# A change to a kernel

A Trainium2 kernel in Tile for eight cores. Each change is traced through the code before it is run; then its result is given, and at the end why.

## The inputs

From the reference program:

~~~python
kernel_name = 'mk_prb_d1_jaxref_r8_91c94c'
~~~

The reference program's inputs, by name, type and shape, before any split over the cores:

~~~text
L0_attn_x: bfloat16 [8, 512, 128]
L0_attn_Wq: bfloat16 [128, 512]
L0_attn_Wk: bfloat16 [128, 512]
L0_attn_Wv: bfloat16 [128, 512]
L0_attn_Wa: bfloat16 [128, 512]
L0_attn_ba: bfloat16 [512]
L0_attn_Wo: bfloat16 [512, 128]
L0_attn_gamma: bfloat16 [128]
L0_attn_beta: bfloat16 [128]
L0_ffn_Wqkv: bfloat16 [6, 128, 3072]
L0_ffn_q_scale: bfloat16 [6, 64]
L0_ffn_k_scale: bfloat16 [6, 64]
L0_ffn_Wo: bfloat16 [6, 1024, 128]
L0_ffn_ln_g: bfloat16 [6, 128]
L0_ffn_ln_b: bfloat16 [6, 128]
L0_ffn_W1: bfloat16 [6, 128, 682]
L0_ffn_b1: bfloat16 [6, 682]
L0_ffn_W2: bfloat16 [6, 341, 128]
L0_ffn_b2: bfloat16 [6, 128]
~~~

## The kernel

This version passes the check below.

~~~python
import numpy as np
import ml_dtypes
from concourse import mybir
import concourse.bass as bass
F32 = mybir.dt.float32
BF = mybir.dt.bfloat16
ALU = mybir.AluOpType
ACT = mybir.ActivationFunctionType
AX = mybir.AxisListType
NEG = -1e30
NL = 6
ACTB = 2
FOFF = 400
C = 256
bf = ml_dtypes.bfloat16
def input_shard_spec():
    return {"L0_attn_x": (("core_a", "core_b", "hbm"), None, None)}
def _consts():
    P = np.arange(128)
    cols = {}
    parts = []
    n = 0
    def put(name, arr):
        nonlocal n
        a = np.zeros((128, arr.shape[1]), np.float32)
        a[: arr.shape[0]] = arr
        cols[name] = (n, arr.shape[1])
        parts.append(a)
        n += arr.shape[1]
    put("ident", np.eye(128))
    put("cen", np.eye(128) - 1.0 / 128)
    put("mean", np.full((128, 128), 1.0 / 128))
    nq = np.zeros((128, 4, 128))
    for p in P:
        for g in range(4):
            nq[p, g, 4 * g + p // 32] = 1
    put("nq", nq.reshape(128, 512))
    sel = np.zeros((16, 4, 128))
    for g in range(4):
        for a in range(4):
            sel[4 * g + a, g, 32 * a : 32 * a + 32] = 1
    put("sel", sel.reshape(16, 512))
    i4 = np.zeros((33, 128))
    for w in range(4):
        i4[:32, 32 * w : 32 * w + 32] = np.eye(32)
    i4[32, :32] = 1
    put("i4", i4)
    i = np.arange(32)[:, None]
    j = np.arange(64)[None, :]
    band = np.where((i <= j) & (j <= i + 32), 0.0, NEG)
    m1 = np.zeros((33, 2, 64))
    m1[:32, 0] = band
    m1[:32, 1] = band
    m1[32, 0, :32] = NEG
    put("m1", m1.reshape(33, 128))
    put("m1z", m1[:32].reshape(32, 128))
    half = np.arange(0, 64, 2).astype(np.float64)
    inv = 1.0 / 10000.0 ** (half / 64)
    t = np.arange(512)
    ang = t[None, :] * inv[:, None]
    sc = ((half + 25.6) / 89.6)[:, None] ** ((t - 256) / 16.0)[None, :]
    cs, sn = np.cos(ang), np.sin(ang)
    base = np.stack([cs * sc, sn * sc, cs / sc, sn / sc], 1)
    put("base", np.tile(base, (4, 1, 1)).reshape(128, 2048))
    tt = np.arange(128)
    M = np.zeros((128, 9, 128))
    T0, T1 = tt[:, None], tt[None, :]
    for li, h in enumerate([1, 2, 4, 8, 16, 32, 64]):
        same = (T0 // h) == (T1 // h)
        odd = ((T1 // h) % 2) == 1
        M[:, li] = same & np.where(odd, T0 <= T1, T0 > T1)
    M[:, 7] = T0 <= T1
    M[:, 8] = T0 > T1
    put("M", M.reshape(128, 1152))
    mk = np.zeros((128, 6, 32))
    s = np.arange(32)[:, None]
    u = np.arange(32)[None, :]
    for li, h in enumerate([0, 1, 2, 4, 8, 16]):
        m = (s == u) if h == 0 else (((s // h) % 2 == 0) & (u // h == s // h + 1))
        mk[:, li] = np.tile(m, (4, 1))
    put("mk", mk.reshape(128, 192))
    nk = np.zeros((128, 128))
    nk[:64, :64] = 1
    nk[64:, 64:] = 1
    put("nk", nk)
    o1 = np.zeros((128, 256))
    o1[0] = 1
    put("ones", o1)
    return np.concatenate(parts, 1).astype(bf), cols
def kernel(tc, ins, outs):
    nc = tc.nc
    V, S, G, T = nc.vector, nc.scalar, nc.gpsimd, nc.tensor
    out = outs[0]
    carr, cc = _consts()
    cdram = nc.inline_tensor(carr, name="kconsts")
    idf = nc.inline_tensor(np.eye(128, dtype=np.float32), name="kident")
    x_in = ins["L0_attn_x"]
    pools = [
        tc.sbuf_pool(name="cst", bufs=1),
        tc.sbuf_pool(name="wt", bufs=1),
        tc.sbuf_pool(name="wk", bufs=2),
        tc.sbuf_pool(name="gl", bufs=1),
        tc.psum_pool(name="ps", bufs=1),
    ]
    cst, wt, wk, gl, pp = [p.__enter__() for p in pools]
    ptag = ["p"]
    def sm(name, dt=F32):
        if name == "s1":
            return pp.tile([128, 512], F32, name=name, tag="s", bufs=2)
        return pp.tile([128, 512 if dt == F32 else 1024], dt, name=name, tag=ptag[0], bufs=(4 if ptag[0] == "p" else 2))
    mm = T.matmul
    ncol = carr.shape[1]
    c0, c1, c2 = cc["nq"][0], cc["base"][0], cc["M"][0]
    Wq, Wo_, W1_, W2_, B1_ = (ins["L0_ffn_" + k] for k in ("Wqkv", "Wo", "W1", "W2", "b1"))
    xtok = cst.tile([128, 4, 128], BF, name="xtok")
    call = cst.tile([128, ncol], BF, name="call")
    qks = cst.tile([12, 64], BF, name="qks")
    vecs = cst.tile([56, 128], BF, name="vecs")
    G.memset(vecs[:], 0.0)
    wqkv, wqk, wo, w1, w2 = [], [], [], [], []
    def load_qk(l):
        a = wt.tile([128, 2048], BF, name="wst", tag="wst", bufs=1)
        nc.sync.dma_start(out=a[:], in_=Wq[l][:, 0:2048])
        return a
    def load_layer(l, a, first=False):
        qk = wt.tile([128, 8, 2, 4, 32], BF, name="wqk", tag="wqk", bufs=2)
        for s_ in range(2):
            src = a[:, 1024 * s_ : 1024 * s_ + 1024].rearrange("c (g a x d) -> c x g a d", g=4, a=4, x=2)
            for x in range(2):
                dst = qk[:, 4 * s_ : 4 * s_ + 4, x]
                if not first:
                    G.tensor_copy(dst, src[:, x])
                elif x == 0:
                    V.tensor_copy(dst, src[:, x])
                else:
                    G.tensor_copy(dst, src[:, x])
        av = wt.tile([128, 1024], BF, name="wvv", tag="wvv", bufs=2)
        nc.sync.dma_start(out=av[:], in_=Wq[l][:, 2048:3072])
        o = wt.tile([128, 8, 128], BF, name="wo", tag="wo", bufs=2)
        nc.sync.dma_start(out=o[:], in_=Wo_[l].rearrange("(k p) c -> p k c", p=128))
        u = wt.tile([128, 2, 384], BF, name="w1", tag="w1", bufs=2)
        G.memset(u[:, :, 341:384], 0.0)
        nc.sync.dma_start(out=u[:, :, 0:341], in_=W1_[l].rearrange("c (x n) -> c x n", x=2))
        d = wt.tile([128, 3, 128], BF, name="w2", tag="w2", bufs=2)
        G.memset(d[64:128, 2, :], 0.0)
        nc.sync.dma_start(out=d[:, 0:2, :], in_=W2_[l][0:256].rearrange("(k p) c -> p k c", p=128))
        nc.sync.dma_start(out=d[0:85, 2, :], in_=W2_[l][256:341])
        wqk.append(qk)
        wqkv.append(av)
        wo.append(o)
        w1.append(u)
        w2.append(d)
    nc.sync.dma_start(out=xtok[:], in_=x_in[0].rearrange("(a p) c -> p a c", p=128))
    nc.scalar.dma_start(out=call[:, 0:c0], in_=cdram[:, 0:c0])
    a0 = load_qk(0)
    nc.scalar.dma_start(out=qks[0:6, :], in_=ins["L0_ffn_q_scale"][:, :])
    nc.scalar.dma_start(out=qks[6:12, :], in_=ins["L0_ffn_k_scale"][:, :])
    nc.scalar.dma_start(out=call[:, c1:c2], in_=cdram[:, c1:c2])
    nc.sync.dma_start(out=call[:, c0:c1], in_=cdram[:, c0:c1])
    def load_vecs():
        nc.sync.dma_start(out=vecs[0:6, :], in_=ins["L0_ffn_ln_g"][:, :])
        nc.sync.dma_start(out=vecs[6:12, :], in_=ins["L0_ffn_ln_b"][:, :])
        nc.sync.dma_start(out=vecs[12:18, :], in_=ins["L0_ffn_b2"][:, :])
        nc.sync.dma_start(out=vecs[18:19, :], in_=ins["L0_attn_gamma"][:].unsqueeze(0))
        nc.sync.dma_start(out=vecs[19:20, :], in_=ins["L0_attn_beta"][:].unsqueeze(0))
        for x in range(2):
            r0 = 20 + 18 * x
            nc.sync.dma_start(out=vecs[r0 : r0 + 12, :], in_=B1_[:, 341 * x : 341 * x + 256].rearrange("l (m p) -> l m p", p=128))
            nc.sync.dma_start(out=vecs[r0 + 12 : r0 + 18, 0:85], in_=B1_[:, 341 * x + 256 : 341 * x + 341])
    gW = {}
    ba = cst.tile([128, 512], BF, name="ba")
    gWo = wt.tile([128, 4, 128], BF, name="gWo")
    identf = cst.tile([128, 128], F32, name="identf")
    for k in ("Wq", "Wk", "Wv", "Wa"):
        gW[k] = wt.tile([128, 512], BF, name="g" + k)
    def late_loads():
        for k in ("Wq", "Wk", "Wv", "Wa"):
            nc.sync.dma_start(out=gW[k][:], in_=ins["L0_attn_" + k][:, :])
        nc.sync.dma_start(out=gWo[:], in_=ins["L0_attn_Wo"][:].rearrange("(k p) c -> p k c", p=128))
        G.memset(ba[:], 0.0)
        nc.sync.dma_start(out=ba[0:1, :], in_=ins["L0_attn_ba"][:].unsqueeze(0))
        nc.sync.dma_start(out=call[:, c2:ncol], in_=cdram[:, c2:ncol])
        nc.sync.dma_start(out=identf[:], in_=idf[:, :])
    def K(name, rows=128):
        o, w = cc[name]
        return call[0:rows, o : o + w]
    ident, cenM, meanM = K("ident"), K("cen"), K("mean")
    nq = K("nq").rearrange("p (g m) -> p g m", g=4)
    sel = K("sel").rearrange("p (g m) -> p g m", g=4)
    i4 = K("i4")
    m1 = K("m1").rearrange("p (t j) -> p t j", t=2)
    m1z = K("m1z").rearrange("p (t j) -> p t j", t=2)
    base = K("base").rearrange("p (s t) -> p s t", s=4)
    Mx = K("M").rearrange("p (l t) -> p l t", l=9)
    mk = K("mk").rearrange("p (l t) -> p l t", l=6)
    nk = K("nk")
    ones = K("ones")
    eps = cst.tile([128, 1], F32, name="eps")
    G.memset(eps[:], 1e-5)
    one1 = cst.tile([128, 1], F32, name="one1")
    G.memset(one1[:], 1.0)
    vws = []
    for c in range(2):
        vw = cst.tile([128, 8, 512], BF, name=f"vw{c}")
        if c == 0:
            G.memset(vw[0:32, 0, :], 0.0)
            G.memset(vw[64:96, 0, :], 0.0)
        vws.append(vw)
    S.preload_act_table_set("natural_log_exp_and_others")
    last = [None]
    nosync = mybir.DependencyInfo(mybir.DependencyClass.NoSync, mybir.DependencyReason.DATA)
    def act(*a, **k):
        ins_ = S.activation(*a, **k)
        if last[0] is not None:
            tc.add_manual_dep(ins_.ins, last[0].ins.name, nosync, reason="act set")
        since.append(ins_)
        return ins_
    since = []
    def act_gelu(parts):
        before = list(since)
        with tc.high_priority(offset=5000):
            gs = [act(o, i_, ACT.Gelu, bias=b_) for o, i_, b_ in parts]
        with tc.high_priority(offset=5000):
            p_ = S.preload_act_table_set("natural_log_exp_and_others")
        for g_ in gs:
            tc.add_manual_dep(p_.ins, g_.ins.name, nosync, reason="act set")
        last[0] = p_
        since.clear()
    def ln_core(src, n, o32, nm):
        cen = sm("cen_" + nm)
        mm(cen[:, 0:n], cenM, src, start=True, stop=True)
        sq = wk.tile([128, n], BF, name="lnsq", tag=f"lnsq{n}", bufs=(1 if n > 256 else 2))
        S.activation(sq[:], cen[:, 0:n], ACT.Square)
        va = cen[:, 256 : 256 + n]
        mm(va, meanM, sq[:], start=True, stop=True)
        lv = wk.tile([128, n], F32, name="lnlv", tag=f"lnlv{n}", bufs=(1 if n > 256 else 2))
        act(lv[:], va, ACT.Ln, bias=eps[:])
        rs = wk.tile([128, n], F32, name="lnrs", tag=f"lnrs{n}", bufs=(1 if n > 256 else 2))
        act(rs[:], lv[:], ACT.Exp, scale=-0.5)
        V.tensor_mul(o32, cen[:, 0:n], rs[:])
    xp = sm("xp", BF)
    for a in range(4):
        T.transpose(xp[:, 128 * a : 128 * a + 128], xtok[:, a, :], ident)
    xT = cst.tile([128, 512], BF, name="xT")
    V.tensor_copy(xT[:], xp[:, 0:512])
    load_layer(0, a0, True)
    load_vecs()
    xn = cst.tile([128, 512], F32, name="xn")
    for c in range(2):
        ln_core(xT[:, C * c : C * c + C], C, xn[:, C * c : C * c + C], "x0")
    pq = sm("pq")
    qkr = cst.tile([12, 2, 4, 32], BF, name="qkr")
    V.tensor_copy(qkr[:], qks[:].rearrange("l (x d) -> l x d", x=2).unsqueeze(2).to_broadcast([12, 2, 4, 32]))
    for x in range(2):
        mm(pq[:, 12 * x : 12 * x + 12], qkr[:, x].rearrange("l a d -> l (a d)"), ident[0:12, 0:12], start=True, stop=True)
    qkv_s = cst.tile([128, 2, 12], F32, name="qkv_s")
    V.tensor_copy(qkv_s[:], pq[:, 0:24].rearrange("p (x l) -> p x l", x=2))
    nqs = cst.tile([128, 2, 12], F32, name="nqs")
    V.tensor_scalar(nqs[:], qkv_s[:], -1.0, None, op0=ALU.mult)
    def tables(l):
        tabs = []
        for s in range(2):
            tb = wk.tile([128, 2, 2, 512], BF, name=f"tab{s}", tag=f"tab{s}", bufs=1)
            ci = 6 * s + l
            for x in range(2):
                V.tensor_scalar(tb[:, 0, x, :], base[:, 2 * s, :], qkv_s[:, x, ci : ci + 1], None, op0=ALU.mult)
                src = (qkv_s if x == 0 else nqs)[:, x, ci : ci + 1]
                V.tensor_scalar(tb[:, 1, x, :], base[:, 2 * s + 1, :], src, None, op0=ALU.mult)
            tabs.append(tb)
        return tabs
    def first_xs(c):
        xs = wk.tile([128, 290], BF, name="xs", tag=f"xs{c}")
        src = xn[:, C * c : C * c + C]
        V.tensor_copy(xs[0:64, 32 : 32 + C], src[0:64])
        V.tensor_copy(xs[64:128, 33 : 33 + C], src[64:128])
        return xs
    def halo_xs(c, xs, prev):
        if c == 0:
            G.memset(xs[:, 0:33], 0.0) if False else None
            G.memset(xs[:, 0:32], 0.0)
            G.memset(xs[64:128, 32:33], 0.0)
        else:
            G.tensor_copy(xs[:, 0:32], prev[:, 256:288])
            G.tensor_copy(xs[64:128, 32:33], prev[64:128, 288:289])
    def attn(l, c, xs, xres, res):
        cur = xs[:, 32 : 32 + C]
        tsl = slice(C * c, C * c + C)
        Rq = wk.tile([128, 4, 2, C], BF, name="Rq", tag=f"Rq{c}", bufs=1)
        Rk = wk.tile([128, 4, 2, 32 + C], BF, name="Rk", tag=f"Rk{c}", bufs=1)
        hist["Rk", l, c] = Rk
        if c == 0:
            G.memset(Rk[:, :, :, 0:32], 0.0)
        else:
            G.tensor_copy(Rk[:, :, :, 0:32], hist["Rk", l, 0][:, :, :, C : C + 32])
        def proj(s, gg, raw):
            for g2 in range(2):
                g = 2 * gg + g2
                pb = sm("qkp")
                wv = wqk[l][:, 4 * s + g].rearrange("c x a d -> c x (a d)")
                for x in range(2):
                    mm(pb[:, C * x : C * x + C], wv[:, x], cur, start=True, stop=True)
                S.activation(raw[:, g].rearrange("p x t -> p (x t)"), pb[:], ACT.Copy)
        def rot(s, gg, raw, dst, eng):
            gsl = slice(2 * gg, 2 * gg + 2)
            tb = tabd[l][s]
            t1 = wk.tile([128, 2, 2, C], BF, name="t1", tag="t1", bufs=3)
            V.tensor_mul(t1[:], raw[:, gsl], tb[:, 0, :, tsl].unsqueeze(1).to_broadcast([128, 2, 2, C]))
            uu = wk.tile([128, 2, 2, C], BF, name="uu", tag="uu", bufs=3)
            eng.tensor_mul(uu[:], raw[:, gsl], tb[:, 1, :, tsl].unsqueeze(1).to_broadcast([128, 2, 2, C]))
            V.tensor_add(dst[:, gsl, 0], t1[:, :, 0], uu[:, :, 1])
            V.tensor_add(dst[:, gsl, 1], t1[:, :, 1], uu[:, :, 0])
        def norm(s, np_):
            nn = wk.tile([128, C], F32, name="nn", tag=f"nn{c}", bufs=1)
            V.tensor_scalar(nn[:], np_[:, 0:C], 1e-24, None, op0=ALU.max)
            act(nn[:], nn[:], ACT.Ln)
            rr = wk.tile([128, C], BF, name="rr", tag=f"rr{s}{c}", bufs=1)
            act(rr[:], nn[:], ACT.Exp, scale=-0.5)
            return rr
        def bcmul(rr, gg, dst):
            gsl = slice(2 * gg, 2 * gg + 2)
            bc = wk.tile([128, 2, C], BF, name="bc", tag="bc", bufs=2)
            bp = sm("bcp")
            for g2 in range(2):
                mm(bp[:, C * g2 : C * g2 + C], sel[:, 2 * gg + g2, :], rr[:], start=True, stop=True)
            S.activation(bc[:].rearrange("p g t -> p (g t)"), bp[:], ACT.Copy)
            V.tensor_mul(dst[:, gsl], dst[:, gsl], bc[:].unsqueeze(2).to_broadcast([128, 2, 2, C]))
        def squares(s, gg, raw, np_, eng):
            sq = wk.tile([128, 2, 2, C], BF, name=f"sq{s}", tag=f"sq{s}", bufs=2)
            eng.tensor_mul(sq[:], raw[:, 2 * gg : 2 * gg + 2], raw[:, 2 * gg : 2 * gg + 2])
            for g2 in range(2):
                g = 2 * gg + g2
                for x in range(2):
                    mm(np_[:, 0:C], nq[:, g, :], sq[:, g2, x, :], start=(g == 0 and x == 0), stop=(g == 3 and x == 1))
        Kd = Rk[:, :, :, 32:]
        rq = wk.tile([128, 4, 2, C], BF, name="raw0", tag=f"raw0{c}", bufs=1)
        rk = wk.tile([128, 4, 2, C], BF, name="raw1", tag=f"raw1{c}", bufs=1)
        for gg in range(2):
            proj(0, gg, rq)
        npq = sm("npq")
        yield 1.6
        for gg in range(2):
            proj(1, gg, rk)
            squares(0, gg, rq, npq, G)
        yield 2.0
        if c == 0:
            tabd[l] = tables(l)
        npk = sm("npk")
        for gg in range(2):
            squares(1, gg, rk, npk, V)
            rot(0, gg, rq, Rq[:], V)
            yield 2.0
        rrk = norm(1, npk)
        for gg in range(2):
            rot(1, gg, rk, Kd, V)
            yield 2.0
        rrq = norm(0, npq)
        vt_ = wk.tile([128, 2, 1024], BF, name="vtok", tag=f"vtok{c}", bufs=1)
        hist["vt", l, c] = vt_
        Wv = wqkv[l].rearrange("c (k par d) -> c par k d", par=2, d=64)
        for tt in range(2):
            for par in range(2):
                vp = sm("vp")
                mm(vp[:], xs[:, 32 + 128 * tt : 160 + 128 * tt], Wv[:, par], start=True, stop=True)
                S.activation(vt_[:, tt, 512 * par : 512 * par + 512], vp[:], ACT.Copy)
        vw = vws[c]
        for par in range(2):
            ds_ = slice(512 * par, 512 * par + 512)
            for wm in range(4):
                src = vt_[32 * wm : 32 * wm + 32, :, ds_]
                p0 = 64 * par + 32
                nc.sync.dma_start(out=vw[p0 : p0 + 32, wm : wm + 5 : 4, :], in_=src)
                p0 = 64 * par
                if wm < 3:
                    nc.sync.dma_start(out=vw[p0 : p0 + 32, wm + 1 : wm + 6 : 4, :], in_=src)
                else:
                    nc.sync.dma_start(out=vw[p0 : p0 + 32, 4, :], in_=src[:, 0])
                    if c == 1:
                        nc.sync.dma_start(out=vw[p0 : p0 + 32, 0, :], in_=hist["vt", l, 0][96:128, 1, ds_])
        for gg in range(2):
            bcmul(rrk, gg, Kd)
            bcmul(rrq, gg, Rq[:])
            yield 2.5
        ngm = wk.tile([128, 4, 2, 4], F32, name="ngm", tag=f"ngm{c}", bufs=1)
        Pn = wk.tile([128, 2, 2, 64, 8], BF, name="Pn", tag=f"raw1{c}", bufs=1)
        m1c = (m1 if c == 0 else m1z)
        for a in range(4):
            sp = sm("s1")
            spv = sp[:].rearrange("p (t g j) -> p t g j", t=2, g=4)
            mm(spv, i4, m1c.unsqueeze(2).to_broadcast([128, 2, 4, 64]), start=True, stop=False)
            rs_ = slice(32 * a, 32 * a + 32)
            for tt in range(2):
                for g in range(4):
                    for x in range(2):
                        for w in range(4):
                            q0 = 128 * tt + 32 * w
                            o = 256 * tt + 64 * g
                            mm(sp[32 * w : 32 * w + 32, o : o + 64], Rq[rs_, g, x, q0 : q0 + 32], Rk[rs_, g, x, q0 : q0 + 64], start=False, stop=(x == 1 and tt == 1 and g == 3),
                               tile_position=(32 * a, 32 * w))
            V.tensor_reduce(ngm[:, a], spv, axis=AX.X, op=ALU.max, negate=(a < ACTB))
            if a < ACTB:
                V.tensor_scalar(ngm[:, a], ngm[:, a], 8.0, None, op0=ALU.mult)
                for tt in range(2):
                    for g in range(4):
                        act(Pn[:, tt, a % 2, :, a // 2 + 2 * g], spv[:, tt, g], ACT.Exp, scale=8.0, bias=ngm[:, a, tt, g : g + 1])
            else:
                td = wk.tile([128, 2, 4, 64], F32, name="td", tag="td", bufs=2)
                V.tensor_tensor(td[:], spv, ngm[:, a].unsqueeze(3).to_broadcast([128, 2, 4, 64]), op=ALU.subtract)
                act(Pn[:, :, a % 2, :, a // 2 : 8 : 2].rearrange("p t j g -> p t g j"), td[:], ACT.Exp, scale=8.0)
            yield 2.0
        pt = wk.tile([128, 8, C], BF, name="pt", tag=f"pt{c}", bufs=1)
        for tt in range(2):
            hs = wk.tile([128, 2, 32, 8], BF, name="hs", tag=f"hs{c}", bufs=1)
            V.tensor_add(hs[:], Pn[:, tt, :, 0:32], Pn[:, tt, :, 32:64])
            den = wk.tile([128, 16], F32, name="den", tag=f"den{c}", bufs=2)
            V.tensor_reduce(den[:].rearrange("p (r k) -> p r k", r=2), hs[:].rearrange("p r j k -> p r k j"), axis=AX.X, op=ALU.add)
            V.reciprocal(den[:], den[:])
            rd = wk.tile([128, 16], BF, name="rd", tag=f"rd{c}", bufs=2)
            V.tensor_copy(rd[:], den[:])
            V.tensor_mul(Pn[:, tt], Pn[:, tt], rd[:].rearrange("p (r k) -> p r k", r=2).unsqueeze(2).to_broadcast([128, 2, 64, 8]))
            tp = sm("tp", BF)
            for k in range(8):
                T.transpose(tp[:, 128 * k : 128 * k + 128], Pn[:, tt, :, :, k].rearrange("p r j -> p (r j)"), ident)
            S.activation(pt[:, :, 128 * tt : 128 * tt + 128], tp[:].rearrange("p (k q) -> p k q", k=8), ACT.Copy)
            yield 2.0
        ot = wk.tile([128, 8, C], BF, name="ot", tag=f"raw0{c}", bufs=1)
        for kk in range(4):
            op = sm("op")
            for k2 in range(2):
                k = 2 * kk + k2
                for w in range(8):
                    for par in range(2):
                        rs_ = slice(64 * par, 64 * par + 64)
                        o = C * k2 + 32 * w
                        mm(op[rs_, o : o + 32], vw[rs_, w, 64 * k : 64 * k + 64], pt[rs_, k, 32 * w : 32 * w + 32], start=True, stop=True, tile_position=(64 * par, 64 * par))
            S.activation(ot[:, 2 * kk : 2 * kk + 2].rearrange("p k t -> p (k t)"), op[:], ACT.Copy)
            yield 0.7
        prio[c] = FOFF
        yield 0.1
        yp = sm("yp")
        for b in range(8):
            mm(yp[:, 0:C], wo[l][:, b, :], ot[:, b, :], start=(b == 0), stop=(b == 7))
        x2 = wk.tile([128, 258], BF, name="x2s", tag=f"x2s{c}")
        V.tensor_add(x2[0:64, 0:C], yp[0:64, 0:C], xres[0:64])
        V.tensor_add(x2[64:128, 1 : C + 1], yp[64:128, 0:C], xres[64:128])
        x1 = wk.tile([128, C], F32, name="x1", tag=f"x1{c}", bufs=1)
        V.tensor_add(x1[:], yp[:, 0:C], xres)
        res["x2", c], res["x1", c] = x2, x1
        yield 2.5
    colv = cst.tile([128, 56], F32, name="colv")
    def late_vecs():
        late_loads()
        pv = sm("pv")
        mm(pv[:, 0:56], vecs[:], ident[0:56, 0:56], start=True, stop=True)
        V.tensor_copy(colv[:], pv[:, 0:56])
    def ffn(l, c, x2, x2prev, x1, res):
        if c == 0:
            G.memset(x2[64:128, 0:1], 0.0)
        else:
            G.tensor_copy(x2[64:128, 0:1], x2prev[64:128, C : C + 1])
        xh = wk.tile([128, C], BF, name="xh", tag=f"xh{c}", bufs=1)
        ln_core(x2[:, 0:C], C, xh[:], "f")
        yield 2.0
        xf = wk.tile([128, C], BF, name="xf", tag=f"xf{c}", bufs=1)
        V.tensor_scalar(xf[:], xh[:], colv[:, l : l + 1], colv[:, 6 + l : 7 + l], op0=ALU.mult, op1=ALU.add)
        hb = [sm("hp") for _ in range(3)]
        slot = {(1, 0): (0, 0), (1, 1): (0, C), (1, 2): (1, 0), (0, 0): (1, C), (0, 1): (2, 0), (0, 2): (2, C)}
        hp = {}
        for y in (1, 0):
            for m in range(3):
                i_, o = slot[y, m]
                hp[y, m] = hb[i_][:, o : o + C]
                mm(hp[y, m], w1[l][:, y, 128 * m : 128 * m + 128], xf[:], start=True, stop=True)
        def b1c(y, m):
            i_ = 20 + 18 * y + (2 * l + m if m < 2 else 12 + l)
            return colv[:, i_ : i_ + 1]
        yield 3.0
        ge = wk.tile([128, 3, C], BF, name="ge", tag=f"ge{c}", bufs=1)
        act_gelu([(ge[:, m], hp[1, m], b1c(1, m)) for m in range(3)])
        ac = wk.tile([128, 3, C], BF, name="ac", tag=f"ac{c}", bufs=1)
        for m in range(3):
            V.scalar_tensor_tensor(ac[:, m], hp[0, m], b1c(0, m), ge[:, m], op0=ALU.add, op1=ALU.mult)
        yp = sm("y2p")
        for m in range(3):
            mm(yp[:, 0:C], w2[l][:, m, :], ac[:, m, :], start=(m == 0), stop=(m == 2))
        b2 = colv[:, 12 + l : 13 + l]
        xs = None
        if l < NL - 1:
            xs = wk.tile([128, 290], BF, name="xs", tag=f"xs{c}")
            V.scalar_tensor_tensor(xs[0:64, 32 : 32 + C], yp[0:64, 0:C], b2[0:64], x1[0:64], op0=ALU.add, op1=ALU.add)
            V.scalar_tensor_tensor(xs[64:128, 33 : 33 + C], yp[64:128, 0:C], b2[64:128], x1[64:128], op0=ALU.add, op1=ALU.add)
        xo = wk.tile([128, C], F32, name="xo", tag=f"xo{c}", bufs=2)
        V.scalar_tensor_tensor(xo[:], yp[:, 0:C], b2, x1[:], op0=ALU.add, op1=ALU.add)
        res["xs", c], res["xo", c] = xs, xo
        prio[c] = 0
        yield 2.0
    basef = cst.tile([128, 512], F32, name="basef")
    def gla():
        xg1 = gl.tile([128, 512], BF, name="xg1")
        V.tensor_copy(xg1[:], xn[:])
        xg2 = gl.tile([128, 512], BF, name="xg2")
        for c in range(2):
            ln_core(xg1[:, C * c : C * c + C], C, xg2[:, C * c : C * c + C], "g")
        xg = gl.tile([128, 512], BF, name="xg")
        V.tensor_scalar(xg[:], xg2[:], colv[:, 18:19], colv[:, 19:20], op0=ALU.mult, op1=ALU.add)
        G.tensor_add(basef[:], xn[:], xT[:])
        for P in range(4):
            yield from gla_pair(P, xg)
    def flat(t_):
        return t_.rearrange("p a t -> p (a t)")
    def gla_pair(P, xg):
        ps = slice(128 * P, 128 * P + 128)
        qT = gl.tile([128, 512], BF, name="qT")
        kr = gl.tile([128, 512], BF, name="kr")
        for nm, dst in (("Wq", qT), ("Wk", kr)):
            b = sm("gqk")
            mm(b[:], gW[nm][:, ps], xg[:], start=True, stop=True)
            S.activation(dst[:], b[:], ACT.Copy)
        yield 1
        ksq = gl.tile([128, 512], BF, name="ksq")
        G.tensor_mul(ksq[:], kr[:], kr[:])
        n2 = sm("gn2")
        mm(n2[:], nk[:], ksq[:], start=True, stop=True)
        n3 = gl.tile([128, 512], F32, name="n3")
        V.tensor_scalar(n3[:], n2[:], 1e-24, None, op0=ALU.max)
        act(n3[:], n3[:], ACT.Ln)
        act(n3[:], n3[:], ACT.Exp, scale=-0.5)
        kT = gl.tile([128, 512], BF, name="kT")
        G.tensor_mul(kT[:], n3[:], kr[:])
        yield 1
        vt = gl.tile([128, 4, 128], BF, name="vt")
        la = gl.tile([128, 512], F32, name="la")
        b = sm("gv")
        for c in range(4):
            mm(b[:, 128 * c : 128 * c + 128], xg[:, 128 * c : 128 * c + 128], gW["Wv"][:, ps], start=True, stop=True)
        S.activation(vt[:].rearrange("p c t -> p (c t)"), b[:], ACT.Copy)
        z = sm("gz")
        for c in range(4):
            mm(z[:, 128 * c : 128 * c + 128], xg[:, 128 * c : 128 * c + 128], gW["Wa"][:, ps], start=True, stop=False)
            mm(z[:, 128 * c : 128 * c + 128], ones[:, 0:128], ba[:, ps], start=False, stop=True)
        az = gl.tile([128, 512], F32, name="az")
        act(az[:], z[:], ACT.Abs)
        act(az[:], az[:], ACT.Exp, scale=-1.0)
        act(az[:], az[:], ACT.Ln, bias=one1[:])
        V.scalar_tensor_tensor(la[:], z[:], 0.0, az[:], op0=ALU.min, op1=ALU.subtract)
        yield 1
        lhi = gl.tile([128, 512], BF, name="lhi")
        G.tensor_copy(lhi[:], la[:])
        llo = gl.tile([128, 512], BF, name="llo")
        G.tensor_sub(llo[:], la[:], lhi[:])
        af = gl.tile([128, 4, 2, 128], BF, name="af")
        G.memset(af[:].rearrange("p c r t -> p (c r t)"), 0.0)
        def expo(li, dst):
            b = sm("gG")
            for c in range(4):
                cs = slice(128 * c, 128 * c + 128)
                mm(b[:, cs], lhi[:, cs], Mx[:, li, :], start=True, stop=False)
                mm(b[:, cs], llo[:, cs], Mx[:, li, :], start=False, stop=True)
            act(dst[:], b[:], ACT.Exp)
            return b
        acc = gl.tile([128, 2, 4, 32], BF, name="acc")
        def gram(a_, b_, off, sz, step):
            gg_ = [sm("gram"), sm("gram")]
            for c in range(4):
                for b in range(128 // step):
                    for par in range(2):
                        rs_ = slice(64 * par, 64 * par + 64)
                        t0 = 128 * c + step * b
                        pb = step * b if step < 128 else 0
                        mm(gg_[par][pb : pb + sz, sz * c : sz * c + sz], a_[rs_, t0 : t0 + sz], b_[rs_, t0 + off : t0 + off + sz], start=True, stop=True, tile_position=(64 * par, pb))
            return gg_
        def maskmul(dst, gg_, mi):
            for par in range(2):
                V.tensor_mul(dst[:, par], gg_[par][:, 0:128].rearrange("p (n t) -> p n t", t=32), mk[:, mi, :].unsqueeze(1).to_broadcast([128, 4, 32]))
        maskmul(acc[:], gram(kT, qT, 0, 32, 32), 0)
        for li, h in enumerate([1, 2, 4, 8, 16, 32, 64]):
            E_ = gl.tile([128, 512], BF, name="E_", bufs=2)
            expo(li, E_)
            QK = gl.tile([128, 512], BF, name="QK", bufs=2)
            for half_, src in ((0, kT), (1, qT)):
                vsl = lambda t_: t_[:].rearrange("p (n r h) -> p n r h", r=2, h=h)[:, :, half_, :]
                V.tensor_mul(vsl(QK), vsl(E_), vsl(src))
            yield 1
            if h <= 16:
                tmp = gl.tile([128, 2, 4, 32], BF, name="gtmp", bufs=2)
                maskmul(tmp[:], gram(QK, QK, 0, 32, 32), li + 1)
                G.tensor_add(acc[:], acc[:], tmp[:])
            else:
                gg_ = gram(QK, QK, h, h, 2 * h)
                for u in range(64 // h):
                    r0 = 2 * h * u
                    for par in range(2):
                        S.activation(af[r0 : r0 + h, :, par, r0 + h : r0 + 2 * h], gg_[par][r0 : r0 + h, 0 : 4 * h].rearrange("p (n t) -> p n t", t=h), ACT.Copy)
        yield 1
        for b in range(4):
            rs_ = slice(32 * b, 32 * b + 32)
            G.tensor_copy(af[rs_, :, :, 32 * b : 32 * b + 32].rearrange("p c r t -> p r c t"), acc[rs_])
        at = gl.tile([128, 4], F32, name="at")
        E2 = gl.tile([128, 512], BF, name="E_", bufs=2)
        b = expo(7, E2)
        act(at[:], b[:].rearrange("p (c t) -> p c t", c=4)[:, :, 127], ACT.Exp)
        Qp = gl.tile([128, 512], BF, name="Qp", tag="ksq")
        V.tensor_mul(Qp[:], qT[:], E2[:])
        E3 = gl.tile([128, 512], BF, name="E_", bufs=2)
        expo(8, E3)
        Ks = gl.tile([128, 512], BF, name="Ks", tag="kr")
        V.tensor_mul(Ks[:], kT[:], E3[:])
        yield 1
        kst = gl.tile([128, 3, 128], BF, name="kst")
        kb = sm("kstp", BF)
        for c in range(3):
            T.transpose(kb[:, 128 * c : 128 * c + 128], Ks[:, 128 * c : 128 * c + 128], ident)
        S.activation(kst[:].rearrange("p c t -> p (c t)"), kb[:, 0:384], ACT.Copy)
        Sp = None
        Sb = [None]
        kv = sm("kv")
        for c in range(3):
            for par in range(2):
                mm(kv[64 * par : 64 * par + 64, 64 * c : 64 * c + 64], kst[:, c, 64 * par : 64 * par + 64], vt[:, c, 64 * par : 64 * par + 64], start=True, stop=True)
        for c in range(3):
            kvv = kv[:, 64 * c : 64 * c + 64]
            Sn = gl.tile([128, 64], F32, name="Sn", bufs=2)
            if c == 0:
                V.tensor_copy(Sn[:], kvv)
            else:
                V.scalar_tensor_tensor(Sn[:], Sp[:], at[:, c : c + 1], kvv, op0=ALU.mult, op1=ALU.add)
            sb_ = gl.tile([128, 64], BF, name=f"Sb{c}")
            G.tensor_copy(sb_[:], Sn[:])
            Sb.append(sb_)
            Sp = Sn
        yield 1
        oT = gl.tile([128, 512], BF, name="oT")
        o_ = sm("go")
        for c in range(4):
            for par in range(2):
                rs_ = slice(64 * par, 64 * par + 64)
                mm(o_[rs_, 128 * c : 128 * c + 128], vt[:, c, 64 * par : 64 * par + 64], af[:, c, par, :], start=True, stop=(c == 0))
                if c:
                    mm(o_[rs_, 128 * c : 128 * c + 128], Sb[c][rs_, :], Qp[rs_, 128 * c : 128 * c + 128], start=False, stop=True)
        S.activation(oT[:], o_[:], ACT.Copy)
        y = sm("gy")
        mm(y[:], gWo[:, P, :], oT[:], start=True, stop=True)
        V.tensor_add(basef[:], basef[:], y[:])
    xss = [first_xs(0), first_xs(1)]
    tabd = {}
    def stream(c):
        xs, xr = xss[c], xn[:, C * c : C * c + C]
        for l in range(NL):
            if c == 0:
                if l < NL - 1:
                    load_layer(l + 1, load_qk(l + 1))
            halo_xs(c, xs, hist["xs", l] if c else None)
            hist["xs", l] = xs if c == 0 else hist["xs", l]
            yield 0.5
            yield from attn(l, c, xs, xr, res)
            if c == 0:
                hist["x2", l] = res["x2", 0]
            yield from ffn(l, c, res["x2", c], hist["x2", l], res["x1", c], res)
            xs, xr = res["xs", c], res["xo", c][:]
    res, hist = {}, {}
    prio = {}
    ended = []
    def finish(c):
        ptag[0] = "p"
        V.tensor_add(basef[:, C * c : C * c + C], basef[:, C * c : C * c + C], res["xo", c][:])
        mine = cst.tile([128, 256], BF, name=f"mine{c}")
        fo = sm("fo")
        for a in range(2):
            T.transpose(fo[:, 128 * a : 128 * a + 128], basef[:, C * c + a : C * c + C : 2], identf[:])
        S.activation(mine[:], fo[:, 0:256], ACT.Copy)
        every = wt.tile([128, 8, 256], BF, name=f"every{c}", tag="wst", bufs=1) if c == 0 else wt.tile([128, 8, 256], BF, name=f"every{c}", tag="wqk", bufs=2)
        with tc.collective(replica_groups=[list(range(8))], shared_outs=[every[:]], sems=1) as cl:
            (recv,) = cl.sems
            cl.remote_dma_broadcast_einops(every[:], mine[:], remote_sem=recv, repeat="R p f -> S p R f")
            cl.wait_inc(recv, 16, acquire=[every[:]])
        for h, eng in ((0, nc.sync), (1, nc.scalar)):
            eng.dma_start(out=out[4 * h : 4 * h + 4, C * c : C * c + C, :].rearrange("r (p a) c -> p r (a c)", a=2), in_=every[:, 4 * h : 4 * h + 4, :])
    streams = [[0.0, 0, stream(0), 1.0], [24.0, 1, stream(1), 1.0], [30.0, 2, gla(), 4.5]]
    lv = [False]
    while streams:
        cur = min(streams)
        if cur[0] > 8.0 and not lv[0]:
            late_vecs()
            lv[0] = True
        try:
            pr = prio.get(cur[1], 0)
            ptag[0] = "g" if cur[1] == 2 else "p"
            if pr:
                with tc.high_priority(offset=pr):
                    cur[0] += next(cur[2]) * cur[3]
            else:
                cur[0] += next(cur[2]) * cur[3]
        except StopIteration:
            streams.remove(cur)
            if cur[1] < 2:
                ended.append(cur[1])
            if not any(u[1] == 2 for u in streams):
                for c in ended:
                    finish(c)
                ended.clear()
    ptag[0] = "p"
    for p in reversed(pools):
        p.__exit__(None, None, None)
~~~

## The check

Each version is built for the chip and then run in the instruction-level simulator with its race detector on. The run must end, and the outputs must be finite and agree with the reference within bounds. A version can fail by a data race, a semaphore race, a deadlock, NaN or inf, wrong values, a read of memory that it has not written, or a refusal by the build. The simulator fills memory that was never written with NaN and refuses most reads of bytes that still belong to an earlier tile. Tile gives a tile its slot at its first write; tiles of one tag take their slots in the order in which the code first writes them, while other ready work may be reordered; a deadlock over slots is found when the kernel is built.

## Change 1, to the kernel above

~~~diff
--- before.py
+++ after.py
@@ -107,7 +107,7 @@
     def sm(name, dt=F32):
         if name == "s1":
             return pp.tile([128, 512], F32, name=name, tag="s", bufs=2)
-        return pp.tile([128, 512 if dt == F32 else 1024], dt, name=name, tag=ptag[0], bufs=(4 if ptag[0] == "p" else 2))
+        return pp.tile([128, 512 if dt == F32 else 1024], dt, name=name, tag=ptag[0], bufs=(4 if ptag[0] == "p" else 1))
     mm = T.matmul
     ncol = carr.shape[1]
     c0, c1, c2 = cc["nq"][0], cc["base"][0], cc["M"][0]
@@ -336,11 +336,13 @@
         rk = wk.tile([128, 4, 2, C], BF, name="raw1", tag=f"raw1{c}", bufs=1)
         for gg in range(2):
             proj(0, gg, rq)
+        fresh[c] = rq[:, 3, 0, :]
         npq = sm("npq")
         yield 1.6
         for gg in range(2):
             proj(1, gg, rk)
             squares(0, gg, rq, npq, G)
+        fresh[c] = rk[:, 3, 0, :]
         yield 2.0
         if c == 0:
             tabd[l] = tables(l)
@@ -348,10 +350,12 @@
         for gg in range(2):
             squares(1, gg, rk, npk, V)
             rot(0, gg, rq, Rq[:], V)
+            fresh[c] = Rq[:, 2 * gg + 1, 1, :]
             yield 2.0
         rrk = norm(1, npk)
         for gg in range(2):
             rot(1, gg, rk, Kd, V)
+            fresh[c] = Kd[:, 2 * gg + 1, 1, :]
             yield 2.0
         rrq = norm(0, npq)
         vt_ = wk.tile([128, 2, 1024], BF, name="vtok", tag=f"vtok{c}", bufs=1)
@@ -379,6 +383,7 @@
         for gg in range(2):
             bcmul(rrk, gg, Kd)
             bcmul(rrq, gg, Rq[:])
+            fresh[c] = Rq[:, 2 * gg + 1, 1, :]
             yield 2.5
         ngm = wk.tile([128, 4, 2, 4], F32, name="ngm", tag=f"ngm{c}", bufs=1)
         Pn = wk.tile([128, 2, 2, 64, 8], BF, name="Pn", tag=f"raw1{c}", bufs=1)
@@ -421,6 +426,7 @@
             for k in range(8):
                 T.transpose(tp[:, 128 * k : 128 * k + 128], Pn[:, tt, :, :, k].rearrange("p r j -> p (r j)"), ident)
             S.activation(pt[:, :, 128 * tt : 128 * tt + 128], tp[:].rearrange("p (k q) -> p k q", k=8), ACT.Copy)
+            fresh[c] = pt[:, 0:2, 128 * tt : 128 * tt + 128]
             yield 2.0
         ot = wk.tile([128, 8, C], BF, name="ot", tag=f"raw0{c}", bufs=1)
         for kk in range(4):
@@ -433,6 +439,7 @@
                         o = C * k2 + 32 * w
                         mm(op[rs_, o : o + 32], vw[rs_, w, 64 * k : 64 * k + 64], pt[rs_, k, 32 * w : 32 * w + 32], start=True, stop=True, tile_position=(64 * par, 64 * par))
             S.activation(ot[:, 2 * kk : 2 * kk + 2].rearrange("p k t -> p (k t)"), op[:], ACT.Copy)
+            fresh[c] = ot[:, 2 * kk, :]
             yield 0.7
         prio[c] = FOFF
         yield 0.1
@@ -461,6 +468,7 @@
         ln_core(x2[:, 0:C], C, xh[:], "f")
         yield 2.0
         xf = wk.tile([128, C], BF, name="xf", tag=f"xf{c}", bufs=1)
+        fresh[c] = xh[:]
         V.tensor_scalar(xf[:], xh[:], colv[:, l : l + 1], colv[:, 6 + l : 7 + l], op0=ALU.mult, op1=ALU.add)
         hb = [sm("hp") for _ in range(3)]
         slot = {(1, 0): (0, 0), (1, 1): (0, C), (1, 2): (1, 0), (0, 0): (1, C), (0, 1): (2, 0), (0, 2): (2, C)}
@@ -490,6 +498,7 @@
             V.scalar_tensor_tensor(xs[64:128, 33 : 33 + C], yp[64:128, 0:C], b2[64:128], x1[64:128], op0=ALU.add, op1=ALU.add)
         xo = wk.tile([128, C], F32, name="xo", tag=f"xo{c}", bufs=2)
         V.scalar_tensor_tensor(xo[:], yp[:, 0:C], b2, x1[:], op0=ALU.add, op1=ALU.add)
+        fresh[c] = ac[:, 2, :]
         res["xs", c], res["xo", c] = xs, xo
         prio[c] = 0
         yield 2.0
@@ -558,20 +567,21 @@
             act(dst[:], b[:], ACT.Exp)
             return b
         acc = gl.tile([128, 2, 4, 32], BF, name="acc")
-        def gram(a_, b_, off, sz, step):
-            gg_ = [sm("gram"), sm("gram")]
-            for c in range(4):
-                for b in range(128 // step):
-                    for par in range(2):
+        def gram(a_, b_, off, sz, step, use):
+            for par in range(2):
+                gt = sm("gram")
+                for c in range(4):
+                    for b in range(128 // step):
                         rs_ = slice(64 * par, 64 * par + 64)
                         t0 = 128 * c + step * b
                         pb = step * b if step < 128 else 0
-                        mm(gg_[par][pb : pb + sz, sz * c : sz * c + sz], a_[rs_, t0 : t0 + sz], b_[rs_, t0 + off : t0 + off + sz], start=True, stop=True, tile_position=(64 * par, pb))
-            return gg_
-        def maskmul(dst, gg_, mi):
-            for par in range(2):
-                V.tensor_mul(dst[:, par], gg_[par][:, 0:128].rearrange("p (n t) -> p n t", t=32), mk[:, mi, :].unsqueeze(1).to_broadcast([128, 4, 32]))
-        maskmul(acc[:], gram(kT, qT, 0, 32, 32), 0)
+                        mm(gt[pb : pb + sz, sz * c : sz * c + sz], a_[rs_, t0 : t0 + sz], b_[rs_, t0 + off : t0 + off + sz], start=True, stop=True, tile_position=(64 * par, pb))
+                use(par, gt)
+        def maskmul(dst, mi):
+            def use(par, gt):
+                V.tensor_mul(dst[:, par], gt[:, 0:128].rearrange("p (n t) -> p n t", t=32), mk[:, mi, :].unsqueeze(1).to_broadcast([128, 4, 32]))
+            return use
+        gram(kT, qT, 0, 32, 32, maskmul(acc[:], 0))
         for li, h in enumerate([1, 2, 4, 8, 16, 32, 64]):
             E_ = gl.tile([128, 512], BF, name="E_", bufs=2)
             expo(li, E_)
@@ -582,14 +592,14 @@
             yield 1
             if h <= 16:
                 tmp = gl.tile([128, 2, 4, 32], BF, name="gtmp", bufs=2)
-                maskmul(tmp[:], gram(QK, QK, 0, 32, 32), li + 1)
+                gram(QK, QK, 0, 32, 32, maskmul(tmp[:], li + 1))
                 G.tensor_add(acc[:], acc[:], tmp[:])
             else:
-                gg_ = gram(QK, QK, h, h, 2 * h)
-                for u in range(64 // h):
-                    r0 = 2 * h * u
-                    for par in range(2):
-                        S.activation(af[r0 : r0 + h, :, par, r0 + h : r0 + 2 * h], gg_[par][r0 : r0 + h, 0 : 4 * h].rearrange("p (n t) -> p n t", t=h), ACT.Copy)
+                def put_af(par, gt):
+                    for u in range(64 // h):
+                        r0 = 2 * h * u
+                        S.activation(af[r0 : r0 + h, :, par, r0 + h : r0 + 2 * h], gt[r0 : r0 + h, 0 : 4 * h].rearrange("p (n t) -> p n t", t=h), ACT.Copy)
+                gram(QK, QK, h, h, 2 * h, put_af)
         yield 1
         for b in range(4):
             rs_ = slice(32 * b, 32 * b + 32)
@@ -657,6 +667,13 @@
             yield from ffn(l, c, res["x2", c], hist["x2", l], res["x1", c], res)
             xs, xr = res["xs", c], res["xo", c][:]
     res, hist = {}, {}
+    warm = pp.tile([128, 512], F32, name="warm", tag="warm", bufs=1)
+    fresh = {}
+    def keep_warm(c, n):
+        if fresh.get(c) is not None and n:
+            with tc.high_priority(offset=-300):
+                for _ in range(n):
+                    mm(warm[:, 0:256], ident, fresh[c], start=True, stop=True)
     prio = {}
     ended = []
     def finish(c):
@@ -689,6 +706,8 @@
                     cur[0] += next(cur[2]) * cur[3]
             else:
                 cur[0] += next(cur[2]) * cur[3]
+            if cur[1] < 2:
+                keep_warm(cur[1], 4)
         except StopIteration:
             streams.remove(cur)
             if cur[1] < 2:
~~~

### Trace

1. The hunks, in order.
- `sm`: tag "g" goes from 2 slots to 1.
- `attn`: `fresh[c]` is set to slices of `rq`, `rk`, `Rq`, `Kd`, `Rq` again, `pt` and `ot`.
- `ffn`: `fresh[c]` is set to `xh[:]`, then to `ac[:, 2, :]`.
- `gram` and `maskmul`: one "gram" tile per `par`, consumed by a callback `use(par, gt)` before the next is made. The three callers change to match.
- `warm`: a new PSUM tile with its own tag and 1 slot. `keep_warm` issues `n` matmuls of `ident` by `fresh[c]` into `warm[:, 0:256]` under `offset=-300`.
- The driver loop calls `keep_warm(cur[1], 4)` after each step of streams 0 and 1.

2. PSUM space. A slot is 512 fp32 or 1024 bf16, which is 2048 bytes, one bank. Tag "p" has 4, "s" 2, "g" 1 and "warm" 1. That makes 8 banks, exactly the 16 KiB per partition that the Trainium skill gives in "PSUM — Partial Sum Buffer". Before, the total was 4 + 2 + 2 = 8. SBUF gains no tile.

3. Does any GLA code hold two "g" tiles at once, now that one slot exists? The driver sets `ptag[0] = "g"` only for stream 2. `ln_core` uses one `cen` tile and ends reading it in `V.tensor_mul(o32, cen[:, 0:n], rs[:])`. Each of the two `gqk` tiles is read by its Copy before the next. `gn2` ends in the `ALU.max` op. `gv` ends at the Copy into `vt`, then `gz` ends at `la`. `expo` writes its bank and reads it with Exp. For `expo(7, E2)` the returned `b` is read once more into `at`, and that line stands before `expo(8, E3)`. `kb` is copied to `kst` before `kv` is written. All three `kvv` reads precede `go`, whose later matmuls need `Sb[1..3]`, already derived from `kv`. `oT` drains `go` before `gy`, and `basef` drains `gy`. Program order therefore needs only one slot at any point.

4. The old `gram` returned two live tiles, where one slot now exists. Trip `par=0`: `gt = sm("gram")`, its matmuls, then `use(0, gt)` reads it. Trip `par=1`: the next tile waits for that read. For `acc`, 4 x 4 = 16 matmuls fill partitions 0 to 127 and columns 0 to 127, and the callback reads `gt[:, 0:128]`. No unwritten byte is read there.

5. The late trips. At `h=32`, `step=64`: `pb` is 0 or 64, `sz` is 32, so rows 0..31 and 64..95 by 128 columns are written; `put_af` uses `r0` = 0, 64 and reads `gt[r0 : r0 + 32, 0:128]`. At `h=64`, `step=128`: `pb=0`, rows 0..63 by 256 columns are written, and the single `u=0` reads those rows and `0:256`. The closures use `h`, but `use` runs inside `gram`, in the same trip, so late binding cannot change it.

6. Could two row tiles now collide in one bank? Row 0 serves `par=0` and row 64 serves `par=1`, and both tiles take the same bank in turn. "PSUM — Partial Sum Buffer" says that different row tiles may not write one bank at the same time. Here an engine read of all of `par=0`'s result lies between them, and the second tile gets the slot only after the first's release, which depends on all accessors. The matmuls of `par=0` are complete when that read starts. The collision is excluded.

7. `warm`: only TensorE touches it, always from a full 128-row tile, with `start=True` each time. It sits in its own bank, so its clearing of `has_written` bits cannot strike the accumulating groups in "p", "s" or "g". Nothing reads it. No output value can depend on it.

8. Operands of the new matmul. `ident` is bf16 [128, 128]. `rq[:, 3, 0, :]`, `Rq[:, 2 * gg + 1, 1, :]`, `Kd[...]`, `ot[:, 2 * kk, :]`, `xh[:]` and `ac[:, 2, :]` are bf16 [128, 256]. `pt[:, 0:2, ...]` is [128, 2, 128] against a 2-D output of 256. Is the shape difference refused? The kernel already issues `mm(vp[:], xs[...], Wv[:, par])`, where `Wv[:, par]` is [128, 8, 64] and `vp[:]` is [128, 512], so the builder accepts it. 256 columns is below the 512 limit.

9. Are those bytes written first? `proj(0, 1)` writes group 3 of `rq`, and `proj(1, 1)` that of `rk`. `rot` writes both `x` halves of the two groups in `gsl`, including `2 * gg + 1`. `pt[:, :, 128 * tt : ...]` is written whole by the Copy just above. `ot` block `2 * kk` gets 8 windows of 32 columns over both partition halves. `ac` has all 128 rows: the padding of `w1` is memset and `vecs` is memset to zero, so rows past 85 are finite.

10. Is any `fresh[c]` stale, its slot already passed to a newer tile? `rq` serves only yield 1.6; `ot`, which takes `raw0{c}`, comes much later. `rk` serves only the following 2.0; `Pn` takes `raw1{c}` after `fresh` has moved to `Rq`. During the four `a` trips `fresh` is `Rq`, tag `Rq{c}`, next created in the following layer. The first `tt` trip switches to `pt`. `ot` lasts through 0.1, 2.5 and the first `ffn` yield, with no new `raw0{c}`. `xh` lasts for yield 3.0. `ac` lasts for the last 2.0 and the next layer's 0.5, and the next `ac{c}` is made in the next `ffn`. At the first 0.5, `fresh.get(c)` is None. Entries are per stream, so stream 1 cannot hold stream 0's tile.

11. Could the delayed matmuls close a waiting cycle? Each needs its source tile, `ident` and the permanent `warm` slot, and takes no "p" slot. A newer tile, for example `Pn` after `rk`, waits for the warm read, which itself waits for nothing newer. Lower priority only postpones it. How the builder treats a negative `offset` is not printed, and the Trainium skill does not say.

12. `StopIteration` skips `keep_warm`, and `fresh` never holds a tile that `finish` uses, so `finish`, its collective and its "wst" and "wqk" tiles see no new access. `late_vecs` runs at time just over 8, before GLA's 30, hence on tag "p".

13. Weighed up, no place fails. The riskiest new access is the postponed warm read of a recycled tag, such as `rk` before `Pn`; it closes because `fresh[c] = Rq[:, 2 * gg + 1, 1, :]` replaces it before `Pn` is made. The single "g" slot closes through `use(par, gt)`. The forecast is a pass, with the negative offset as the remaining doubt.

Verdict before the run: it passes the check (chance of passing: 86 in 100).

### Result

The version passed the check.

## Why change 1 passed

A near version read memory that it had not written, or went out of bounds:

~~~text
concourse.bass_interp.WorkerFailure: Worker process crashed during simulation: 1 (exit code 1), 2 (exit code 1), 3 (exit code 1), 4 (exit code 1), 5 (exit code 1), 6 (exit code 1), 7 (exit code 1), 8 (exit code 1)
Worker 1 raised RuntimeError: Attempt to read data for sbuf tensor Pn_434 (id: 76) accessed memory that's potentially conflicting with
- raw1_233 (line 336, id: 51)
(The other workers' errors are in this exception's `raised`, and on stderr.)
~~~

From that version to this one:

~~~diff
--- before.py
+++ after.py
@@ -412,5 +412,4 @@
                 V.tensor_tensor(td[:], spv, ngm[:, a].unsqueeze(3).to_broadcast([128, 2, 4, 64]), op=ALU.subtract)
                 act(Pn[:, :, a % 2, :, a // 2 : 8 : 2].rearrange("p t j g -> p t g j"), td[:], ACT.Exp, scale=8.0)
-            fresh[c] = Pn[:, 0, a % 2].rearrange("p j k -> p (j k)")[:, 0:256]
             yield 2.0
         pt = wk.tile([128, 8, C], BF, name="pt", tag=f"pt{c}", bufs=1)
~~~

The easiest place to break is the source that `keep_warm` reads during the four `a` trips, while `Pn` fills piece by piece in the slot `raw1{c}` that `rk` held. Here it stays on `fresh[c] = Rq[:, 2 * gg + 1, 1, :]`, set after `bcmul`: `rot` wrote both halves of those groups, and no later `Rq{c}` tile comes before the next layer.

The near version adds `fresh[c] = Pn[:, 0, a % 2].rearrange("p j k -> p (j k)")[:, 0:256]` inside that loop. Those 256 columns are j 0 to 31 by k 0 to 7. Trip `a = 0` writes `a // 2 + 2 * g`, that is k 0, 2, 4 and 6; the odd k come only at `a = 2`. So 128 of the 256 columns still hold the earlier tile, and the warm matmul reads them. The message names both ends: a read of `Pn_434` that conflicts with `raw1_233`. Trip 1 would likewise lack its odd k (not run).

The deciding rule comes from the stated check and the message: most reads of bytes that still belong to an earlier tile are refused, and such a read by the warm matmul is one of them. The single "g" slot holds because `use(par, gt)` drains each "gram" tile before the next is created.

On a chip. No chip run of this version is shown, and a pass in the simulator leaves that open.

The trace in hindsight. The forecast was right. Steps 9 and 10 decided it: the first names the writer of nearly every source slice (it passes over `xh[:]`, which `ln_core` writes whole), the second states "During the four `a` trips `fresh` is `Rq`", the very choice whose replacement fails in the near version. Step 13 ranks "`rk` before `Pn`" as riskiest; the two tiles and the slot are the right ones, though it does not bring out that the first trip writes only a quarter of each `Pn` row, and only every second column of the slice that the near version reads. The counts of 8 banks, 16 matmuls per `par`, 128 and 256 columns recount correctly. Step 11 left the negative `offset` open, as its handling is not printed; the pass settles that it builds and runs here. The pass also settles the one-slot "g" order of steps 3 to 5.

To carry over. When a filler instruction is added that reads a working tile between the steps that fill it, list which elements of the exact slice are written by that step, strided indices included. A tile that reuses another's slot still holds the old tile's bytes in the gaps.
